# A change to a kernel

A Trainium2 kernel in raw Bass. Each change is traced through the code before it is run; then its result is given, and at the end why.

## The inputs

From the reference program:

~~~python
kernel_name = 'mk_gnn_resnorm_d4_gnn_r16_9bc49c'
~~~

The reference program's inputs, by name, type and shape:

~~~text
x: float32 [3125, 128]
src: int32 [50000]
dst: int32 [50000]
edge_attr_128: float32 [50000, 128]
edge_weight: float32 [50000]
L0_gnn_W1: float32 [128, 128]
L0_gnn_b1: float32 [128]
L0_gnn_W2: float32 [128, 128]
L0_gnn_b2: float32 [128]
L0_gnn_W3: float32 [128, 128]
L0_gnn_b3: float32 [128]
L1_gnn_weight_l: float32 [128, 128]
L1_gnn_weight_r: float32 [128, 128]
L1_gnn_att: float32 [1, 4, 32]
L1_gnn_bias: float32 [128]
L2_gnn_W_f: float32 [384, 128]
L2_gnn_b_f: float32 [128]
L2_gnn_W_s: float32 [384, 128]
L2_gnn_b_s: float32 [128]
L3_gnn_conv_W: float32 [10, 128, 128]
L3_gnn_conv_b: float32 [10, 128]
L3_gnn_ln_g: float32 [10, 128]
L3_gnn_ln_b: float32 [10, 128]
L3_gnn_res_W: float32 [128, 128]
L3_gnn_res_b: float32 [128]
L3_gnn_res_g: float32 [128]
L3_gnn_res_beta: float32 [128]
~~~

## The kernel

This version passes the check below. Parts that the changes do not touch are left out, as marked.

~~~python
import numpy as np
import concourse.bass as bass
from concourse import mybir
F32 = mybir.dt.float32
I32 = mybir.dt.int32
BF16 = mybir.dt.bfloat16
F32R = mybir.dt.float32r
ALU = mybir.AluOpType
ACT = mybir.ActivationFunctionType
AX = mybir.AxisListType
N = 3125
E = 50000
D = 128
T = 125
NS = N // T
# ... lines 16 to 20 left out
ER = T
# ... lines 22 to 24 left out
def wait_alone(eng, c, sem, value):
    eng.wait_ge(sem, value)
    eng.sem_inc(c["ticks"], 1)
class Order:
    def __init__(self, eng, sem):
        self.eng, self.sem, self.n, self.base = eng, sem, 0, 0
    def link(self, ins):
        ins.then_inc(self.sem, 1)
        self.n += 1
        self.eng.wait_ge(self.sem, self.base + self.n)
class Semaphores:
    def __init__(self, nc):
        self.nc, self.taken, self.c, self.stages = nc, [], {}, 0
    def take(self, name):
        self.taken.append(self.nc.alloc_semaphore(name))
        return self.taken[-1]
# ... lines 41 to 49 left out
def dram_scratch(nc):
    return {
        "edges": nc.dram_tensor("edge_list", [E + 128, 4], F32).ap(),
# ... lines 53 to 58 stand in the diff
    }
def constants(g, o, c, ramp_i, ready):
    g.iota(ramp_i, [[1, 640]], base=0, channel_multiplier=0)
    g.iota(c["lane_i"][:, :], [[0, 1]], base=0, channel_multiplier=1)
    g.memset(c["ones"][:, :], 1.0)
    g.memset(c["ident"][:, :], 0.0)
# ... lines 65 to 81 left out
HELD = 2
# ... lines 83 to 88 left out
def edge_lanes(nc, c, d, x_src, x_dst, x_w, x, columns):
    from contextlib import ExitStack
    with ExitStack() as ctx:
        def sb(name, shape, dt=F32):
            return ctx.enter_context(nc.sbuf_tensor(name, shape, dt))
# ... lines 94 to 96 left out
        before = c["h_t"][0:ER, 2 * EC:3 * EC].bitcast(I32)
# ... lines 98 to 149 left out
        (s_ld, s_ls, s_lw, s_pad, s_el, s_st, s_lp, s_thr, s_self, s_mask, s_wp, s_v, s_bl, s_cn, s_sr, s_sz, s_ex, s_sm, s_of, s_sh, s_bg,
         s_lt, s_tab, s_p, s_lx, s_xt, s_xc, s_q, s_k) = (c["sems"].take("lanes_" + n) for n in names)
        s_gl = [c["sems"].take(f"lanes_gathered_{k}") for k in range(GC)]
        s_fix = c["sems"].take("lanes_made_local")
        block = ctx.enter_context(nc.Block(no_gpsimd_drain=True))
        @block.sync
        def _(sp):
# ... lines 157 to 161 left out
            sp.dma_start(d["edges"][E:E + 128, :], pad[:, :]).then_inc(s_st, 16)
            sp.wait_ge(s_el, 1)
            sp.wait_ge(s_wp, 2)
            for r in SPREAD:
                sp.dma_start(d["edges"][0:E, :].rearrange("(p c) w -> p (c w)", p=ER)[r, :], el[r, :, :].rearrange("p c w -> p (c w)")).then_inc(s_st, 16)
        @block.scalar
        def _(act):
            last = (slice(0, ER - 1 - (ER - 1) % 16), slice(ER - 1 - (ER - 1) % 16, ER - 1))
# ... lines 170 to 180 left out
            nc.scalar.activation(el[:, :, 3], qf[:, 0, :], ACT.Copy, scale=float(G)).then_inc(s_wp, 1)
# ... lines 182 to 246 left out
                t = nc.tensor.transpose(p_t[:, s // 4 % GC, s % 4, 0:T], xn[:, s, :], c["ident"][0:T, 0:T])
# ... lines 248 to 256 left out
                    m = nc.tensor.transpose(p_t[:, k, w, :], lanes[:, k, :, w], c["ident"][:, :])
# ... lines 258 to 323 left out
def build_adjacency(nc, c, d, stage, ly):
    from contextlib import ExitStack
    with ExitStack() as ctx:
        def sb(name, shape, dt=F32):
            return ctx.enter_context(nc.sbuf_tensor(name, shape, dt))
# ... lines 329 to 361 left out
         s_af, s_ao, s_t6, s_mb, s_mk, s_d, s_v, s_in, s_rt, s_n, s_t, s_c, s_po, s_of) = (c["sems"].take("build_" + n) for n in names)
        s_st = c["adj_stored"]
        units = [(b, j, u) for b in range(NSP) for j, u in enumerate(UNITS[b])]
        ends = [sum(len(UNITS[k]) for k in range(b + 1)) for b in range(NSP)]
        slot = [(b + NSP - HELD) % 2 for b in range(NSP)]
# ... lines 367 to 410 left out
        def _(dve):
# ... lines 412 to 448 left out
            for n, (b, j, u) in enumerate(units):
# ... lines 450 to 461 left out
                vec.tensor_tensor(cell[:, k, 0:m, :].rearrange("p q (s j) -> p q s j", j=G), marks[:, h % 2, at:at + m, :].unsqueeze(3).to_broadcast([128, m, NS, G]),
                                  members[:, h % 2, at:at + m, :].unsqueeze(2).to_broadcast([128, m, NS, G]), ALU.mult).then_inc(s_oh, 1)
                if n == PLACED_AT:
                    dve.wait_ge(s_xs, 1)
                    vec.tensor_scalar(c["extra_cells"][:, :], xps[:, 0:UO], float(NS * G), float(NS * G * (HELD * GB - 1)), ALU.mult, ALU.add)
                    vec.tensor_scalar(c["extra_column"][:, :], xps[0:1, 0:UO], float(G), float(G * (HELD * GB - 1)), ALU.mult, ALU.add).then_inc(s_xp, 1)
                    vec.tensor_scalar(steps[:, :], c["ramp"][0:1, 0:UO], float(EL), float(EL), ALU.mult, ALU.add).then_inc(s_xv, 1)
                if n == LISTED_AT:
# ... lines 470 to 473 left out
                    vec.tensor_scalar(c["extra_first"][:, :], steps[:, :], float(E), None, ALU.min).then_inc(s_xl, 1)
# ... lines 475 to 490 left out
        def _(pe):
            pe.wait_ge(s_p, 2)
            pe.sem_inc(s_omm, 1)
# ... lines 494 to 531 left out
            nc.tensor.transpose(p_r, c["dinv_n"][:, :], c["ident"][0:T, 0:T]).then_inc(s_t, 1)
        @block.scalar
        def _(act):
            act.sem_inc(s_oc, 1)
# ... lines 536 to 555 left out
            for n, (b, j, u) in enumerate(units):
                act.wait_ge(s_mm, n + 1)
                if b >= 2 and j == 0:
                    act.wait_ge(s_st[slot[b]], b // 2 * 16)
# ... lines 560 to 575 left out
        def _(sp):
# ... lines 577 to 580 left out
            sp.sem_inc(s_of, 16)
            with sp.Fori(lo, hi) as i:
                e0 = sp.value_load(c["extra_first"][0:1, bass.ds(i, 1)], min_val=0, max_val=E)
                sp.dma_start(more[0:EL, bass.ds(i, 1), :].rearrange("p o w -> p (o w)"), d["edges"][bass.ds(e0, EL), :]).then_inc(s_of, 16)
                sp.sem_inc(s_om, 16)
            sp.sem_inc(s_om, 16)
            with sp.Fori(hi, total) as i:
                e0 = sp.value_load(c["extra_first"][0:1, bass.ds(i, 1)], min_val=0, max_val=E)
                sp.dma_start(more[0:EL, bass.ds(i, 1), :].rearrange("p o w -> p (o w)"), d["edges"][bass.ds(e0, EL), :]).then_inc(s_om, 16)
            for b in range(NSP):
                sp.wait_ge(s_blk, b + 1)
                first = ORDER[b] * BW
                sp.dma_start(c["degree_parts"][0:NS, first:first + BW], stage[T:T + 1, slot[b], :, :]).then_inc(s_dg, 16)
                sp.dma_start(d["adj"][ORDER[b]], stage[:, slot[b], :, :]).then_inc(s_st[slot[b]], 16)
            sp.wait_ge(s_dg, NSP * 16)
def shared_tensors(nc):
    def sb(name, shape, dt=F32):
        return nc.alloc_sbuf_tensor(name, shape, dt)
    return {
        "sems": Semaphores(nc),
# ... lines 601 to 608 stand in the diff
    }
CW = 500
COLS = [(k, min(CW, N - k)) for k in range(0, N, CW)]
NB = len(COLS) - 1
EPS = 1e-5
NEG = -float(2 ** 100)
# ... lines 615 to 618 left out
    def sb(name, shape, dt=F32):
        return stack.enter_context(nc.sbuf_tensor(name, shape, dt))
# ... lines 621 to 623 left out
NU = -(-E // 128)
UTL = -(-NU // 128)
FULL = E // 128 - 128 * (UTL - 1)
LAST = E - 128 * (E // 128)
PQ = 4
FILLERS = 6
KP = NU + NS - 1
KP += -KP % 32
NPB = KP // PQ
# ... lines 633 to 638 stand in the diff
        self.nc, self.c, self.d, self.x_src, self.x_dst = nc, c, d, x_src, x_dst
        whole = sb("unit_nodes_i", [128, 2, UTL, 128], I32)
        self.floats = sb("unit_nodes", [128, 2, UTL, 128])
        self.src_i, self.dst_i, self.src_f, self.dst_f = whole[:, 0, :, :], whole[:, 1, :, :], self.floats[:, 0, :, :], self.floats[:, 1, :, :]
        self.lanes = sb("unit_of_lane", [128, UTL])
        self.ends_i = sb("tile_ends_i", [128, NS - 1], I32)
        self.ends = sb("tile_ends", [128, NS - 1])
        self.below = sb("units_below", [128, UTL, NS - 1])
# ... lines 647 to 652 stand in the diff
        self.step = sb("next_lane", [128, 2, 128])
        self.edge = sb("far_lane", [128, 2, 128])
        self.differs = whole.ap().rearrange("p k t e -> p (k t e)")[:, 0:2 * KP].bitcast(F32).rearrange("p (k e) -> p k e", k=2)
        self.breaks = self.work[0:KC, :].rearrange("p (w a e) -> p w a e", w=4, a=4)
        self.broken = self.floats.ap().rearrange("p k t e -> p (k t e)")[0:KC, :].bitcast(BF16).rearrange("k (w a e) -> k w a e", w=4, a=4)
        self.ps = pb("path_psum", [128, 3, 512])
# ... lines 659 to 661 left out
        (self.s_ls, self.s_ld, self.s_pad, self.s_rm, self.s_p, self.s_v, self.s_bl, self.s_cn, self.s_ps, self.s_gr, self.s_pk, self.s_sf, self.s_pr,
         self.s_pd, self.s_dl, self.s_tr, self.s_tc, self.s_st, self.s_sh, self.s_nb, self.s_bm, self.s_bt, self.s_bs, self.s_ba, self.s_bc, self.s_pt) = (
            c["sems"].take("path_" + n) for n in names)
        self.o = None
    def loads(self, act):
        cut, mid = 128 * 128 * (UTL - 1), 128 * (E // 128)
        act.wait_ge(self.s_pad, 1)
        for row, x, sem in ((self.dst_i, self.x_dst, self.s_ld), (self.src_i, self.x_src, self.s_ls)):
            act.dma_start(row[:, 0:UTL - 1, :], x[0:cut].rearrange("(t p e) -> p t e", p=128, e=128)).then_inc(sem, 16)
            act.dma_start(row[0:FULL, UTL - 1, :], x[cut:mid].rearrange("(p e) -> p e", e=128)).then_inc(sem, 16)
# ... lines 672 to 684 stand in the diff
        g.memset(self.dst_i[:, UTL - 1, :], OUTSIDE)
        o.link(g.memset(self.src_i[:, UTL - 1, :], 0))
        pool.sem_inc(self.s_pad, 1)
        o.link(g.iota(self.ends_i[:, :], [[T, NS - 1]], base=T, channel_multiplier=0))
        for t in range(UTL):
# ... lines 690 to 693 left out
        for w, by in enumerate((1, -1)):
# ... lines 695 to 699 left out
        o.link(g.affine_select(out=by_head[:, :], in_=by_head[:, :], compare_op=ALU.is_ge, fill=0.0, base=0,
                               pattern=[[-HF, HEADS]], channel_multiplier=1))
        o.link(g.affine_select(out=by_head[:, :], in_=by_head[:, :], compare_op=ALU.is_ge, fill=0.0, base=HF - 1,
                               pattern=[[HF, HEADS]], channel_multiplier=-1))
        pool.wait_ge(self.s_ls, 48)
        g.tensor_copy(self.src_f[:, :, :], self.src_i[:, :, :]).then_inc(self.s_sf, 1)
    def tensor(self, pe, n):
        nc, c, ps = self.nc, self.c, self.ps
# ... lines 708 to 713 left out
        if n == 3:
            pe.wait_ge(self.s_ps, 1)
            nc.tensor.matmul(ps[:, 1, 0:KP], c["ones"][0:NS - 1, :], self.passed[:, :], start=True, stop=True).then_inc(self.s_gr, 1)
# ... lines 717 to 725 left out
        if n == 7:
            pe.wait_ge(self.s_dl, 2)
            for a in range(4):
                m = nc.tensor.transpose(ps[0:KC, 1, a * 128:(a + 1) * 128], c["pair_dst"][:, a * KC:(a + 1) * KC], c["ident"][:, :])
            m.then_inc(self.s_tr, 1)
            pe.wait_ge(self.s_sh, 1)
            for w, k in enumerate((2, 0)):
                nc.tensor.matmul(ps[:, k, 0:KP], self.step[:, w, :], c["pair_dst"][:, :], start=True, stop=False)
                o, i = ((1, KP), (0, KP - 1)) if w == 0 else ((0, KP - 1), (1, KP))
                m = nc.tensor.matmul(ps[:, k, o[0]:o[1]], self.edge[:, w, :], c["pair_dst"][:, i[0]:i[1]], start=False, stop=True)
            m.then_inc(self.s_nb, 1)
# ... lines 737 to 742 stand in the diff
            m.then_inc(self.s_bt, 1)
        if n == 11:
            pe.wait_ge(self.s_bs, 1)
            pe.wait_ge(self.s_ba, 8)
            for w, e in ((0, 127), (1, 0)):
                for a in range(4):
                    m = nc.tensor.matmul(turned[0:1, w, a, 0:KC], self.breaks[:, 2 + w, a, e:e + 1], c["ident"][0:KC, 0:KC], start=True, stop=True)
            m.then_inc(self.s_pt, 1)
    def vector(self, dve, n):
        c, ps, vec, breaks = self.c, self.ps, self.nc.vector, self.breaks
# ... lines 753 to 761 left out
        if n == 2:
            dve.wait_ge(self.s_cn, 1)
            self.o.link(vec.scalar_tensor_tensor(self.after[:, :], c["lane"][0:NS - 1, 0:1], 1.0, ps[0:NS - 1, 0, 0:1], ALU.add, ALU.add))
            vec.tensor_scalar(self.passed[:, :], c["ramp"][0:NS - 1, 0:KP], self.after[:, 0:1], None, ALU.is_ge).then_inc(self.s_ps, 1)
        if n == 4:
            dve.wait_ge(self.s_gr, 1)
            self.o.link(vec.tensor_tensor(self.unit[:, :], c["ramp"][:, 0:KP], ps[:, 1, 0:KP], ALU.subtract))
            for t in range(UTL):
# ... lines 770 to 783 stand in the diff
            dve.wait_ge(self.s_nb, 1)
            for w, k in enumerate((2, 0)):
# ... lines 786 to 791 stand in the diff
                vec.tensor_tensor_scan(breaks[:, 2, a, :], breaks[:, 0, a, :], breaks[:, 0, a, :], 0.0, ALU.min, ALU.min).then_inc(self.s_ba, 1)
                vec.tensor_tensor_scan(breaks[:, 3, a, ::-1], breaks[:, 1, a, ::-1], breaks[:, 1, a, ::-1], 0.0, ALU.min, ALU.min).then_inc(self.s_ba, 1)
            dve.wait_ge(self.s_ba, 8)
            vec.tensor_copy(self.broken[:, :, :, :], breaks[:, :, :, :]).then_inc(self.s_bc, 1)
        if n == 12:
            dve.wait_ge(self.s_pt, 1)
            vec.tensor_copy(c["lane_passes"][0:1, :, :].rearrange("o w (a k) -> o w a k", a=4), turned[0:1, :, :, 0:KC])
# ... lines 799 to 806 left out
class Layers:
    def __init__(self, nc, c, ctx, tag, weights, vectors, norm, ring=None):
        sb, _ = scope(nc, ctx)
        self.c, self.tag, self.norm, self.weights, self.vectors = c, tag, norm, weights, vectors
        self.held = 0 if ring is None else HELD
        self.L = L = len(weights)
# ... lines 813 to 821 left out
    def take_weights(self):
        self.s_w = self.c["sems"].take(self.tag + "_weights_loaded")
    def take(self):
        self.s_a = [self.c["sems"].take(f"{self.tag}_adjacency_loaded_{k}") for k in range(2)]
    def make_ring(self, nc, ctx):
        sb, _ = scope(nc, ctx)
        self.ring = sb(self.tag + "_adjacency", [128, 2, NS, BW])
        self.take()
        self.s_first = [self.c["sems"].take(f"{self.tag}_first_adjacency_loaded_{k}") for k in range(FIRST_PARTS)]
        self.loads = 0
    def load(self, sp, d, n):
        sp.dma_start(self.ring[:, n % 2, :, :], d["adj"][n % NSP]).then_inc(self.s_a[n % 2], 16)
    def load_layer(self, eng, l):
        eng.dma_start(self.w[:, l, :], self.weights[l]).then_inc(self.s_w, 16)
        for r, v in enumerate(self.vectors):
            eng.dma_start(self.rows[r * self.L + l:r * self.L + l + 1, :], v[l].unsqueeze(0)).then_inc(self.s_w, 16)
# ... lines 838 to 840 left out
    def begin_ring(self, eng, d):
        for k, sem in enumerate(self.s_first):
            part = slice(k * NS // FIRST_PARTS, (k + 1) * NS // FIRST_PARTS)
            eng.dma_start(self.ring[:, 0, part, :], d["adj"][0][:, part, :]).then_inc(sem, 16)
# ... lines 845 to 851 left out
class NormTail:
    def __init__(self, nc, c, ctx, tag, other, work):
        sb, _ = scope(nc, ctx)
# ... lines 855 to 858 left out
        (self.s_t, self.s_c, self.s_sq, self.s_vr, self.s_ln, self.s_dv, self.s_o, self.s_e) = (c["sems"].take(f"{tag}_{n}") for n in (
# ... lines 860 to 892 left out
class NormHead:
    def __init__(self, nc, c, tag):
        self.nc, self.c = nc, c
        (self.s_t, self.s_c, self.s_sq, self.s_vr, self.s_ln, self.s_dv, self.s_o) = (c["sems"].take(f"{tag}_{n}") for n in (
# ... lines 897 to 934 left out
        sb, _ = scope(nc, ctx)
# ... lines 936 to 942 left out
        (self.s_t, self.s_tt, self.s_m, self.s_c, self.s_sq, self.s_v, self.s_ln, self.s_dv, self.s_o) = (c["sems"].take(f"out_{n}") for n in (
            "sum_ready", "tiles_turned", "features_summed", "tiles_centred", "squares_ready", "squares_summed", "log_ready", "deviation_ready", "tiles_scaled"))
        self.s_st = [c["sems"].take(f"out_stored_{k}") for k in range(2)]
# ... lines 946 to 976 left out
        vec = self.nc.vector
# ... lines 978 to 997 left out
class TablesTail:
    def __init__(self, nc, c, d, ctx, norm, weights, rows, room, path):
        sb, _ = scope(nc, ctx)
# ... lines 1001 to 1004 left out
        self.room = room[0:T, 0:NS * D].rearrange("r (s f) -> r s f", s=NS)
        self.s_w, self.s_m, self.s_p, self.s_r, self.s_c = (c["sems"].take("gat_" + n) for n in (
            "weights_loaded", "tiles_multiplied", "parts_ready", "rest_ready", "sources_copied"))
        self.s_st = [c["sems"].take(f"gat_sources_stored_{k}") for k in range(2)]
    def use(self, ps):
        self.target, self.source = ps[0:T, 0, :, :], ps[0:T, 1, :, :]
    def load(self, eng):
        for k, w in enumerate(self.weights):
            eng.dma_start(self.w[:, k * D:(k + 1) * D], w).then_inc(self.s_w, 16)
# ... lines 1014 to 1019 left out
        for t, ps in enumerate((self.target, self.source)):
# ... lines 1021 to 1051 left out
        sb, pb = scope(nc, ctx)
# ... lines 1053 to 1056 left out
        self.ps = pb("identity_psum", [128, 512])
        (self.s_y, self.s_sq, self.s_vr, self.s_ln, self.s_dv, self.s_nm, self.s_o, self.s_x) = (c["sems"].take("identity_" + n) for n in (
            "multiplied", "squares_ready", "variance_ready", "log_ready", "deviation_ready", "normed", "out", "added"))
# ... lines 1060 to 1112 left out
def gcn_layers(nc, c, d, ly, tail, path=None, branch=None, nodes=None, tables=None, head=None):
    from contextlib import ExitStack
    L, tag, norm, w, ring, nv = ly.L, ly.tag, ly.norm, ly.w, ly.ring, ly.nv
    depth = L if branch is None else L - 1
    with ExitStack() as ctx:
        sb, pb = scope(nc, ctx)
# ... lines 1119 to 1138 left out
            c["sems"].take(f"{tag}_{n}") for n in names)
        s_mr, s_lo = c["sems"].take(f"{tag}_mean_weights_ready"), c["sems"].take(f"{tag}_squares_split")
# ... lines 1141 to 1183 left out
            nc.tensor.transpose(vp[:, 0:nv * L], ly.rows[:, :], c["ident"][0:nv * L, 0:nv * L]).then_inc(s_vt, 1)
# ... lines 1185 to 1307 left out
        def _(dve):
# ... lines 1309 to 1312 left out
            if head is None:
                dve.wait_ge(ly.s_w, ly.loads)
# ... lines 1315 to 1317 left out
            if norm:
# ... lines 1319 to 1322 left out
                vec.tensor_tensor(w[:, :, :], w[:, :, :], wm[:, 1, :].unsqueeze(2).to_broadcast([128, L, D]), ALU.subtract).then_inc(s_cs, 1)
                dve.wait_ge(s_vt, 1)
                vec.tensor_copy(vecs[:, :], vp[:, 0:nv * L]).then_inc(s_cs, 1)
            else:
                dve.wait_ge(s_vt, 1)
                vec.tensor_copy(vecs[:, :], vp[:, 0:nv * L]).then_inc(s_vec, 1)
            def scale(l, b):
# ... lines 1330 to 1332 left out
                vec.tensor_tensor(h[l % 2][:, s0:s0 + k, :], hp[0:T, m % 2, 0:k, :],
                                  c["dinv_n"][:, s0:s0 + k].unsqueeze(2).to_broadcast([T, k, D]), ALU.mult).then_inc(s_hs, 1)
            for b in range(NSP):
                if head is not None:
                    if b == 0:
# ... lines 1338 to 1340 left out
                        vec.tensor_tensor(vecs[:, 0:L], vecs[:, 0:L], vp[:, BIAS:BIAS + L], ALU.subtract).then_inc(s_vec, 1)
# ... lines 1342 to 1384 left out
def four(nc, eng, table, b, top):
    return nc.values_load_multi_w_load_instructions(
        table[0:1, b * PQ:(b + 1) * PQ], engines=(eng.engine,), min_val=0, max_val=top,
        skip_runtime_bounds_check_because="a pair's tile is a count of NS - 1 comparisons, its unit the pair's place less that count")[1]
SB = 16
NSB = KP // SB
# ... lines 1391 to 1397 stand in the diff
        sb, pb = scope(nc, ctx)
        HW = HF + 1
        SW = HEADS * HW
        L = PQ * 128
        NL = HEADS * SB
        att_c = sb("att_column", [128, 1])
        att_bd = c["att_by_head"]
        first = sb("superblock_first_node", [T, NSB])
# ... lines 1406 to 1411 stand in the diff
        far = sb("node_distance", [128, PQ, T])
        oh = sb("att_node_onehot", [128, 4, PQ, T])
        low = sb("score_terms_sloped", [128, 2, L])
        u = sb("score_terms", [128, 3, L])
# ... lines 1416 to 1438 left out
        names = ("inputs_loaded", "passes_ready", "att_ready", "first_spread", "first_ready", "sums_cleared", "onehot_t", "distance", "onehot",
                 "terms_sum", "terms_sloped", "terms", "scores", "scores_copied", "scores_turned", "max_so_far", "lane_max", "ends_turned", "ends_copied", "ends_run", "beside",
                 "change", "change_guarded", "side_turned", "side_copied", "left_max", "max", "less_max", "share", "share_spread", "scale",
# ... lines 1442 to 1448 stand in the diff
        def at(i, t):
            s, r = divmod(i - PER_SB - t, PER_SB)
            return s if r == 0 and 0 <= s < NSB else None
        LATE, AHEAD = NPB + 2 - BEHIND, 2
        def sums(b):
# ... lines 1454 to 1477 stand in the diff
                    if s >= 3:
                        sp.wait_ge(s_d, s - 2)
# ... lines 1480 to 1489 stand in the diff
                sp.wait_ge(s_bk[s % 3], 16 * HEADS * (s // 3 + 1))
# ... lines 1491 to 1499 stand in the diff
                    o = p_z[:, b % 2, q * 128:(q + 1) * 128]
                    nc.tensor.matmul(o, xj[:, b % HOLD, q, :], c["ident"][:, :], start=True, stop=False, is_transpose=True)
                    for p in range(PARTS):
                        m = nc.tensor.matmul(o, rows[:, p, bass.ds(tile[q], 1), :].rearrange("r o f -> r (o f)"), oht[:, b % 2, q * 128:(q + 1) * 128],
# ... lines 1504 to 1514 left out
            def turn_scores(s):
# ... lines 1516 to 1518 left out
                nc.tensor.transpose(p_T, sc_e[:, :], c["ident"][:, :]).then_inc(s_T, 1)
            def turn_ends(s):
                pe.wait_ge(s_lt, s + 1)
                nc.tensor.matmul(p_r[:, 0:NL], lane_top[:, 127:128], c["ident"][0:NL, 0:NL], start=True, stop=True)
                nc.tensor.matmul(p_r[:, NL:2 * NL], lane_top[:, 0:1], c["ident"][0:NL, 0:NL], start=True, stop=True).then_inc(s_r, 1)
# ... lines 1524 to 1528 left out
            def weights(s):
# ... lines 1530 to 1533 left out
                if s >= 1:
                    pe.wait_ge(s_wc, PER_SB * s)
                    pe.wait_ge(s_msg, PER_SB * s)
                nc.tensor.transpose(p_w[:, 0:NL], wt[:, :], c["ident"][0:NL, 0:NL]).then_inc(s_w, 1)
# ... lines 1538 to 1543 left out
            def scatter(b):
                pe.wait_ge(s_msg, b + 1)
# ... lines 1546 to 1554 left out
            nc.tensor.matmul(p_x[0:T, 0:NSB], c["ones"][0:1, 0:T], c["pair_dst"][0:1, 0:KP:SB], start=True, stop=True).then_inc(s_fs, 1)
# ... lines 1556 to 1575 left out
        def _(act):
            nc.scalar.preload_act_table_set(LOG_EXP)
            def copy_weights(b):
                act.wait_ge(s_w, b // PER_SB + 1)
                if b >= 1:
                    act.wait_ge(s_msg, b)
# ... lines 1582 to 1602 left out
            def copy_scores(s):
                act.wait_ge(s_s, PER_SB * (s + 1))
# ... lines 1605 to 1619 left out
            def exponents(s):
                act.wait_ge(s_d, s + 1)
                if s >= 1:
                    act.wait_ge(s_w, s)
# ... lines 1624 to 1644 left out
        def _(dve):
# ... lines 1646 to 1650 left out
                i = vec.tensor_copy(passes[:, :, w, :, o:o + SB], c["lane_passes"][0:1, w, :].rearrange("o (s j) -> o s j", j=SB).unsqueeze(2).to_broadcast([1, NSB, HEADS, SB]))
# ... lines 1652 to 1659 left out
            def onehots_t(b):
                dve.wait_ge(s_dr[b % 4], 16 * (b // 4 + 1))
                if b >= 2:
                    dve.wait_ge(s_z, b - 1)
                vec.tensor_scalar(oht[:, b % 2, :], dr[0:T, b % 4, :], c["lane"][0:T, 0:1], None, ALU.is_equal).then_inc(s_oht, 1)
# ... lines 1665 to 1707 left out
            def carried(s):
# ... lines 1709 to 1711 left out
                vec.scalar_tensor_tensor(scale[:, :], p_k, first[:, s:s + 1], others[:, s:s + 1].to_broadcast([T, HEADS]), ALU.mult, ALU.add).then_inc(s_sl, 1)
            def message(b):
                dve.wait_ge(s_wc, b + 1)
                r = b % PER_SB * PQ
                spread = p_w[:, 0:NL].rearrange("p (h j) -> p j h", h=HEADS)[:, r:r + PQ, :]
# ... lines 1717 to 1723 stand in the diff
                if carries:
                    dve.wait_ge(s_sl, s + 1)
                    dve.wait_ge(s_O, PQ * b)
                    for w in range(2):
                        heads = acc[:, w, bass.ds(tile[0], 1), :].rearrange("r o (h f) -> r (o h) f", h=HEADS)
                        vec.tensor_tensor(heads, heads, scale[:, :].unsqueeze(2).to_broadcast([T, HEADS, HW]), ALU.mult).then_inc(s_rs, 1)
# ... lines 1730 to 1737 left out
            for i in range(NPB + BEHIND + 1):
# ... lines 1739 to 1750 left out
                if i > BEHIND:
                    merge(i - BEHIND - 1)
                if at(i, 2) is not None:
                    maxima(at(i, 2))
class Bridge:
    def __init__(self, nc, c, ctx):
        sb, _ = scope(nc, ctx)
# ... lines 1758 to 1765 stand in the diff
        eng.dma_start(self.bias[:, 0:D], b_f.unsqueeze(0).to_broadcast([T, D])).then_inc(self.s_w, 16)
# ... lines 1767 to 1773 stand in the diff
    with ExitStack() as ctx:
        sb, pb = scope(nc, ctx)
        HW, W, NG_ = HF + 1, 2 * D, len(GROUPS)
        near, wide = room
# ... lines 1778 to 1781 left out
        xj = near[:, 0:4 * PQ * W].rearrange("p (k q f) -> p k q f", k=4, q=PQ)
        e_n = sb("edge_features", [128, 4, PQ, D])
        e_t = sb("edge_features_t", [128, 2, PQ * 128])
        dr = sb("gate_node_rows", [128, 4, PQ * 128], BF16)
# ... lines 1786 to 1815 left out
        (s_e, s_sg, s_si, s_y, s_tt, s_t, s_c, s_sq, s_vr, s_l1, s_dv, s_o, s_mt, s_ms, s_sc, s_p0, s_r, s_p1, s_p2) = (
            c["sems"].take("bridge_" + n) for n in names)
        s_st = [c["sems"].take(f"bridge_sources_stored_{k}") for k in range(4)]
# ... lines 1819 to 1821 left out
        (s_w, s_wn, s_cl, s_oh, s_oht, s_eT, s_et, s_z, s_zr, s_ab, s_ex, s_ln, s_sp, s_gt, s_msg, s_A, s_O, s_fin, s_pl, s_fp) = (
            c["sems"].take("gate_" + n) for n in names)
        s_g = [c["sems"].take(f"gate_sources_gathered_{k}") for k in range(4)]
        s_ed = [c["sems"].take(f"gate_edges_loaded_{k}") for k in range(4)]
        s_dr = [c["sems"].take(f"gate_node_rows_loaded_{k}") for k in range(4)]
# ... lines 1827 to 1829 left out
        def store(queue, g):
            s0, n = GROUPS[g]
            queue.wait_ge(s_sc, g + 1)
            for r in SPREAD:
                queue.dma_start(d["p_src"][s0 * T:(s0 + n) * T, :].rearrange("(s r) f -> r s f", r=T)[r, :, :], stage[g % 4][r, 0:n, :]).then_inc(s_st[g % 4], 16)
        @block.gpsimd
# ... lines 1836 to 1841 stand in the diff
                if b >= 4:
# ... lines 1843 to 1849 stand in the diff
                c0, n = SPANS[j]
                pool.wait_ge(s_O, PQ * (DONE[j] + 1))
# ... lines 1852 to 1854 left out
        def _(sp):
            def edges(b):
                k = b % 4
                if b >= 4:
                    sp.wait_ge(s_oht, b - 3)
                sp.dma_start(dr[:, k, :], d["pair_dst"][b * PQ:(b + 1) * PQ, :].rearrange("k e -> (k e)").unsqueeze(0).to_broadcast([128, PQ * 128])
                             ).then_inc(s_dr[k], 16)
# ... lines 1862 to 1864 left out
                for q in range(PQ):
                    sp.dma_start(e_n[:, k, q, :], ea[bass.ds(first[q], 128), :]).then_inc(s_ed[k], 16)
            sp.dma_start(we[:, 0:D], w_f[2 * D:3 * D, :]).then_inc(s_w, 16)
            sp.dma_start(we[:, D:W], w_s[2 * D:3 * D, :]).then_inc(s_w, 16)
# ... lines 1869 to 1876 left out
            sp.wait_ge(ly.s_w, ly.loads)
            for b in range(NPB - 4, NPB):
                sp.wait_ge(s_ed[b % 4], 16 * PQ * (b // 4 + 1))
                sp.wait_ge(s_dr[b % 4], 16 * (b // 4 + 1))
        @block.tensor
        def _(pe):
# ... lines 1883 to 1888 left out
                    m = nc.tensor.transpose(p_t[:, k, 0:T], y[:, g % 2, k, :], c["ident"][0:T, 0:T])
# ... lines 1890 to 1910 left out
            def targets(g):
# ... lines 1912 to 1917 left out
                for k in range(n):
                    m = nc.tensor.matmul(p_tgt[g % 2][:, k, :], c["x_t"][:, (s0 + k) * T:(s0 + k + 1) * T], br.w[:, 0, :], start=True, stop=True)
                m.then_inc(s_mt, 1)
            def transposes(b):
                pe.wait_ge(s_ed[b % 4], 16 * PQ * (b // 4 + 1))
                if b >= 1:
                    pe.wait_ge(s_et, b)
                for q in range(PQ):
# ... lines 1926 to 1932 stand in the diff
                    pe.wait_ge(s_p2, b + 1)
                if b in (1, 2):
                    pe.wait_ge(s_r, NG_ - 2 + b)
                if b >= CORES:
                    pe.wait_ge(s_msg, b - CORES + 1)
# ... lines 1938 to 1944 left out
            def keep_busy(n):
                pe.wait_ge(s_et, NPB)
                for _ in range(n):
                    nc.tensor.matmul(p_e[:, :], rows[:, 0, 0, 0:128], rows[:, 0, 1:3, :].rearrange("r s f -> r (s f)"), start=True, stop=True)
            def scatter(b):
                pe.wait_ge(s_msg, b + 1)
# ... lines 1951 to 1956 left out
            for i in range(NG_ + 2):
# ... lines 1958 to 1961 left out
                if i == 2:
                    pe.wait_ge(br.s_n, 2)
# ... lines 1964 to 2046 left out
        def _(dve):
            vec = nc.vector
            vec.memset(eps[:, :], EPS).then_inc(s_e, 1)
            def normed(g):
# ... lines 2051 to 2058 left out
                vec.tensor_tensor(y[:, g % 2, 0:n, :].rearrange("r s (h f) -> r (s h) f", h=HEADS), a[:, :, :, 0:HF].rearrange("r s h f -> r (s h) f"),
                                  inv[:, g % 2, 0:n, :].rearrange("r s h -> r (s h)").unsqueeze(2).to_broadcast([T, n * HEADS, HF]), ALU.mult).then_inc(s_y, 1)
# ... lines 2061 to 2087 left out
            def copy_places(b):
# ... lines 2089 to 2091 left out
                vec.tensor_copy(places[:, 0:n], c["pair_dst"][:, b * PQ:b * PQ + n]).then_inc(s_pl, 1)
            def onehots(b):
                dve.wait_ge(s_dr[b % 4], 16 * (b // 4 + 1))
                if b >= 2:
                    dve.wait_ge(s_z, b - 1)
                vec.tensor_scalar(oht[:, b % 2, :], dr[0:T, b % 4, :], c["lane"][0:T, 0:1], None, ALU.is_equal).then_inc(s_oht, 1)
# ... lines 2098 to 2101 left out
                vec.tensor_tensor(oh[:, b % 4, :, :], c["ramp"][:, 0:T].unsqueeze(1).to_broadcast([128, PQ, T]),
                                  place.unsqueeze(2).to_broadcast([128, PQ, T]), ALU.is_equal).then_inc(s_oh, 1)
            def add(b):
                dve.wait_ge(s_z, b + 1)
                dve.wait_ge(s_g[b % 4], 16 * PQ * (b // 4 + 1))
                if b >= 2:
                    dve.wait_ge(s_sp, b - 1)
                vec.tensor_tensor(z[:, b % 2, :, :], core_of(b), xj[:, b % 4, :, :], ALU.add).then_inc(s_zr, 1)
            def softplus(b):
                dve.wait_ge(s_ln, b + 1)
                if b >= 1:
                    dve.wait_ge(s_msg, b)
                vec.scalar_tensor_tensor(sp_[:, :, :], z[:, b % 2, :, :], 0.0, core_of(b), ALU.max, ALU.add).then_inc(s_sp, 1)
            def message(b):
# ... lines 2116 to 2119 left out
                vec.tensor_tensor(msg[:, b % 2, :, :], gate_of(b), sp_[:, :, D:W], ALU.mult).then_inc(s_msg, 1)
# ... lines 2121 to 2135 left out
            for i in range(NG_ + 3):
# ... lines 2137 to 2140 left out
                if i == 0:
                    dve.wait_ge(br.s_w, br.LOADS)
                    vec.tensor_scalar(br.w[:, :, 0:D], br.w[:, :, 0:D], -1.0, None, ALU.mult).then_inc(br.s_n, 1)
                    vec.tensor_scalar(br.bias[:, 0:D], br.bias[:, 0:D], -1.0, None, ALU.mult).then_inc(br.s_n, 1)
                if i == 3:
                    dve.wait_ge(br.s_n, 2)
# ... lines 2147 to 2150 left out
                if i == 3:
                    dve.wait_ge(s_w, 32)
# ... lines 2153 to 2181 left out
def graph_network(nc, a, out):
    from contextlib import ExitStack
    c = shared_tensors(nc)
    c["sems"].begin(c)
    d = dram_scratch(nc)
    c["adj_stored"] = [c["sems"].take(f"adjacency_columns_stored_{k}") for k in range(2)]
    c["dinv_loaded"], c["dinv_stored"] = c["sems"].take("dinv_loaded"), c["sems"].take("dinv_stored")
    L = a["L3_gnn_conv_W"].shape[0]
# ... lines 2190 to 2193 left out
    near = middle.enter_context(nc.sbuf_tensor("near_room", [128, PARTS * NS * D // 2], F32))
    rows = near[0:T, :].bitcast(BF16).rearrange("r (p s f) -> r p s f", p=PARTS, s=NS)
    with ExitStack() as held:
        sb, _ = scope(nc, held)
# ... lines 2198 to 2215 left out
        gcn_layers(nc, c, d, ly, norm, path=path, tables=TablesTail(nc, c, d, held, norm, (a["L1_gnn_weight_l"], a["L1_gnn_weight_r"]), rows, near, path))
    c["sems"].end()
    wf, ws = a["L2_gnn_W_f"], a["L2_gnn_W_s"]
    with middle:
        sb, _ = scope(nc, middle)
        wide = sb("wide_room", [128, 2 * NS * HEADS * (HF + 1)])
# ... lines 2222 to 2228 stand in the diff
    c["sems"].end()
    with layers as ctx:
        lz.make_ring(nc, ctx)
        branch = Residual(nc, c, ctx, L)
# ... lines 2233 to 2255 left out
~~~

## The check

Each version is built for the chip and then run in the instruction-level simulator with its race detector on. The run must end, and the outputs must be finite and agree with the reference within bounds. A version can fail by a data race, a semaphore race, a deadlock, NaN or inf, wrong values, a read of memory that it has not written, or a refusal by the build. The simulator fills memory that was never written with NaN and refuses most reads of bytes that still belong to an earlier tile.

## Change 1, to the kernel above

~~~diff
--- before.py
+++ after.py
@@ -53,6 +53,7 @@
         "adj": nc.dram_tensor("adjacency", [NSP, 128, NS, BW], F32).ap(),
         "dinv": nc.dram_tensor("dinv_row", [N], F32).ap(),
         "h_r": nc.dram_tensor("gat_source_rows", [N, D], F32).ap(),
+        "pair_src": nc.dram_tensor("pair_src_lanes", [128, KP], I32).ap(),
         "pair_dst": nc.dram_tensor("pair_dst_rows", [KP, 128], BF16).ap(),
         "breaks": nc.dram_tensor("segment_break_rows", [4, KP, 128], BF16).ap(),
         "p_src": nc.dram_tensor("gate_source_rows", [N, 2 * D], F32).ap(),
@@ -601,8 +602,8 @@
         "ramp": sb("ramp", [128, 640]),
         "lane_i": sb("lane_i", [128, 1], I32), "lane": sb("lane", [128, 1]),
         "ones": sb("ones", [128, 128]), "ident": sb("ident", [128, 128]), "mean_w": sb("mean_w", [128, 128]), "center_w": sb("center_w", [128, 128]),
-        "pair_src": sb("pair_src", [128, KP], I32), "pair_dst": sb("pair_dst_local", [128, KP]),
-        "lane_passes": sb("pair_passes", [1, 2, KP]), "pair_tile": sb("pair_tile", [1, KP], I32), "pair_node": sb("pair_first_node_i", [1, KP], I32), "pair_edge": sb("pair_first_edge", [1, KP], I32),
+        "unit_src": sb("unit_src", [128, KP], I32), "pair_dst": sb("pair_dst_local", [128, KP]),
+        "lane_passes": sb("pair_passes", [1, 2, KP]), "pair_words": sb("pair_words", [65, KP], I32), "pair_node": sb("pair_first_node_i", [1, KP], I32), "pair_edge": sb("pair_first_edge", [1, KP], I32),
         "att_by_head": sb("att_by_head", [128, HEADS]),
         "dinv_n": sb("dinv_nodes", [T, NS]), "dinv_b": sb("dinv_all", [128, N]),
         "x_t": sb("x_t", [128, N]), "h_t": sb("h_t", [128, N]),
@@ -633,6 +634,9 @@
 LAYERS_AT = 20
 KC = KP // 4
 OUTSIDE = 4000
+UNITS_HELD = 48
+UNITS_GATHERED = NU + 1
+LANDED_BEHIND = 6
 class EdgePath:
     def __init__(self, nc, c, d, ctx, x_src, x_dst, room):
         sb, pb = scope(nc, ctx)
@@ -647,6 +651,8 @@
         self.after = sb("pairs_up_to_tile", [NS - 1, 1])
         self.unit, self.shift = (room[:, NS * D + k * KP:NS * D + (k + 1) * KP] for k in range(2))
         self.passed = room[0:NS - 1, NS * D + 2 * KP:NS * D + 3 * KP]
+        self.turns = room[32:33, NS * D + 2 * KP:NS * D + 3 * KP]
+        self.pair_src = self.unit.bitcast(I32)
         self.work = sb("path_work", [128, 16 * 128])
         self.pick = self.work[:, 0:UTL * KP].rearrange("p (t k) -> p t k", t=UTL)
         self.dstt = sb("pair_dst_turned", [KC, 4, 128], BF16)
@@ -672,13 +678,15 @@
             act.dma_start(row[FULL:FULL + 1, UTL - 1, 0:LAST], x[mid:E].unsqueeze(0)).then_inc(sem, 16)
     def stores(self, act, n):
         if n == 9:
+            act.wait_ge(self.s_dl, 2)
+            act.dma_start(self.d["pair_src"], self.pair_src[:, :]).then_inc(self.s_st, 16)
             act.wait_ge(self.s_tc, 1)
             act.dma_start(self.d["pair_dst"].rearrange("(a k) e -> k a e", a=4), self.dstt[:, :, :]).then_inc(self.s_st, 16)
         if n == 11:
             act.wait_ge(self.s_bc, 1)
             act.dma_start(self.d["breaks"].rearrange("w (a k) e -> k w a e", a=4), self.broken[:, :, :, :]).then_inc(self.s_st, 16)
         if n == 13:
-            act.wait_ge(self.s_st, 32)
+            act.wait_ge(self.s_st, 48)
     def pool(self, pool):
         g = self.nc.gpsimd
         o = Order(pool, self.s_p)
@@ -737,6 +745,8 @@
         if n == 9:
             pe.wait_ge(self.s_tc, 1)
             pe.wait_ge(self.s_bm, 2)
+            for t in range(UTL):
+                nc.tensor.transpose(ps[:, 0, t * 128:(t + 1) * 128], self.src_f[:, t, :], c["ident"][:, :])
             for w in range(2):
                 for a in range(4):
                     m = nc.tensor.transpose(turned[:, w, a, :], self.differs[:, w, a * KC:(a + 1) * KC], c["ident"][:, :])
@@ -770,14 +780,19 @@
                 i = vec.tensor_scalar(self.pick[:, t, :], self.unit[:, :], self.lanes[:, t:t + 1], None, ALU.is_equal)
             i.then_inc(self.s_pk, 1)
             vec.tensor_scalar(self.shift[:, :], ps[:, 1, 0:KP], float(T), None, ALU.mult)
-            vec.tensor_copy(c["pair_tile"][:, :], ps[0:1, 1, 0:KP])
+            vec.tensor_copy(c["pair_words"][0:1, :], ps[0:1, 1, 0:KP])
             vec.tensor_scalar(c["pair_node"][:, :], ps[0:1, 1, 0:KP], float(T), None, ALU.mult)
-            self.o.link(vec.tensor_scalar(c["pair_edge"][:, :], self.unit[0:1, :], 128.0, None, ALU.mult))
+            vec.tensor_scalar(c["pair_edge"][:, :], self.unit[0:1, :], 128.0, None, ALU.mult)
+            vec.tensor_scalar(c["pair_words"][64:65, :], self.unit[64:65, :], 1.0 + LANDED_BEHIND, None, ALU.add)
+            self.o.link(vec.tensor_scalar(self.turns[:, :], self.unit[32:33, :], float(UNITS_HELD), None, ALU.is_ge))
+            for k in range(2, (UNITS_GATHERED - 1) // UNITS_HELD + 1):
+                self.o.link(vec.scalar_tensor_tensor(self.turns[:, :], self.unit[32:33, :], float(k * UNITS_HELD), self.turns[:, :], ALU.is_ge, ALU.add))
+            self.o.link(vec.scalar_tensor_tensor(c["pair_words"][32:33, :], self.turns[:, :], -float(UNITS_HELD), self.unit[32:33, :], ALU.mult, ALU.add))
         if n == 6:
             dve.wait_ge(self.s_pd, 1)
             vec.tensor_tensor(c["pair_dst"][:, :], ps[:, 2, 0:KP], self.shift[:, :], ALU.subtract).then_inc(self.s_dl, 1)
             dve.wait_ge(self.s_pr, 1)
-            vec.tensor_copy(c["pair_src"][:, :], ps[:, 0, 0:KP]).then_inc(self.s_dl, 1)
+            vec.tensor_copy(self.pair_src[:, :], ps[:, 0, 0:KP]).then_inc(self.s_dl, 1)
         if n == 8:
             dve.wait_ge(self.s_tr, 1)
             vec.tensor_copy(self.dstt[:, :, :].rearrange("k a e -> k (a e)"), ps[0:KC, 1, :]).then_inc(self.s_tc, 1)
@@ -786,6 +801,7 @@
                 vec.tensor_tensor(self.differs[:, w, :], ps[:, k, 0:KP], c["pair_dst"][:, :], ALU.not_equal).then_inc(self.s_bm, 1)
         if n == 10:
             dve.wait_ge(self.s_bt, 1)
+            vec.tensor_copy(c["unit_src"][:, 0:UNITS_GATHERED], ps[:, 0, 0:UNITS_GATHERED])
             vec.tensor_scalar(breaks[:, 0:2, :, :].rearrange("k w a e -> k w (a e)"), ps[0:KC, 1:3, :], NEG, None, ALU.mult).then_inc(self.s_bs, 1)
             dve.wait_ge(self.s_bs, 1)
             for a in range(4):
@@ -1391,7 +1407,7 @@
 PER_SB = SB // PQ
 BEHIND = PER_SB + 4
 BRIDGE_AT = 30
-HOLD = BEHIND + 6
+HOLD = BEHIND + 3
 def attention(nc, c, d, att, rows, acc, meanwhile):
     from contextlib import ExitStack
     with ExitStack() as ctx:
@@ -1406,6 +1422,7 @@
         others = sb("superblock_other_nodes", [T, NSB])
         breaks = sb("lane_breaks", [NL, 3, 4, 128], BF16)
         passes = sb("lane_passes", [1, NSB, 2, HEADS, SB + 1], BF16)
+        held = sb("unit_rows", [128, UNITS_HELD, D])
         xj = sb("source_rows", [128, HOLD, PQ, D])
         dr = sb("att_node_rows", [128, 4, L], BF16)
         oht = sb("att_node_onehot_t", [T, 2, L], BF16)
@@ -1442,7 +1459,9 @@
                  "weights_by_lane", "weights", "weights_copied", "messages", "pair_sums", "rescaled", "node_sums", "halves_added")
         (s_in, s_ps, s_at, s_fs, s_fr, s_cl, s_oht, s_far, s_oh, s_z, s_lo, s_u, s_s, s_sc, s_T, s_up, s_lt, s_r, s_rc, s_rn, s_bd,
          s_fl, s_dp, s_c, s_cc, s_hf, s_tp, s_d, s_k, s_kk, s_sl, s_x, s_w, s_wc, s_msg, s_A, s_rs, s_O, s_hv) = (c["sems"].take("att_" + n) for n in names)
-        s_g = [c["sems"].take(f"att_sources_gathered_{k}") for k in range(HOLD)]
+        s_gi = c["sems"].take("att_gathers_issued")
+        s_g = [c["sems"].take(f"att_unit_gathered_{k}") for k in range(LANDED_BEHIND + 2)]
+        s_cp = [c["sems"].take(f"att_sources_copied_{k}") for k in range(HOLD)]
         s_dr = [c["sems"].take(f"att_node_rows_loaded_{k}") for k in range(4)]
         s_bk = [c["sems"].take(f"att_breaks_loaded_{k}") for k in range(3)]
         block = ctx.enter_context(nc.Block(no_gpsimd_drain=True))
@@ -1454,24 +1473,43 @@
             return p_z if b >= LATE and (b - LATE) % 2 == 0 else p_a
         @block.gpsimd
         def _(pool):
-            for b in range(NPB):
-                if b >= HOLD:
-                    pool.wait_ge(s_msg, b - HOLD + 1)
-                for q in range(PQ):
-                    pool.indirect_dma_start(xj[:, b % HOLD, q, :], None, d["h_r"],
-                                            bass.IndirectOffsetOnAxis(ap=c["pair_src"][:, b * PQ + q:b * PQ + q + 1], axis=0)).then_inc(s_g[b % HOLD], 16)
-            for b in range(NPB - HOLD, NPB):
-                pool.wait_ge(s_g[b % HOLD], 16 * PQ * (b // HOLD + 1))
+            def landed(u):
+                pool.wait_ge(s_g[u % len(s_g)], 16 * (u // len(s_g) + 1))
+            for u in range(UNITS_GATHERED):
+                if u >= LANDED_BEHIND:
+                    landed(u - LANDED_BEHIND)
+                done = (u + PQ - UNITS_HELD + NS - 1) // PQ - 1
+                if u % PQ == 0 and done >= 0:
+                    pool.wait_ge(s_cp[done % HOLD], 16 * PQ * (done // HOLD + 1))
+                pool.indirect_dma_start(held[:, u % UNITS_HELD, :], None, d["h_r"], bass.IndirectOffsetOnAxis(ap=c["unit_src"][:, u:u + 1], axis=0),
+                                        engine_sem=s_gi).then_inc(s_g[u % len(s_g)], 16)
+            pool.wait_ge(s_gi, UNITS_GATHERED)
+            for u in range(UNITS_GATHERED, UNITS_GATHERED + LANDED_BEHIND):
+                landed(u - LANDED_BEHIND)
+                pool.sem_inc(s_gi, 1)
             for s0, n in GROUPS:
                 pool.wait_ge(s_O, min(NU + s0 + n, KP))
                 nc.gpsimd.tensor_tensor(acc[:, 0, s0:s0 + n, :], acc[:, 0, s0:s0 + n, :], acc[:, 1, s0:s0 + n, :], ALU.add).then_inc(s_hv, 1)
             pool.wait_ge(s_hv, len(GROUPS))
         @block.sync
         def _(sp):
+            def node_rows(b):
+                if b >= 4:
+                    sp.wait_ge(s_oht, b - 3)
+                sp.dma_start(dr[:, b % 4, :], d["pair_dst"][b * PQ:(b + 1) * PQ, :].rearrange("k e -> (k e)").unsqueeze(0).to_broadcast([128, L])
+                             ).then_inc(s_dr[b % 4], 16)
+            def copies(b):
+                slot = four(nc, sp, c["pair_words"][32:33, :], b, UNITS_HELD - 1)
+                last = sp.value_load(c["pair_words"][64:65, b * PQ + PQ - 1:b * PQ + PQ], min_val=1, max_val=UNITS_GATHERED + LANDED_BEHIND)
+                if b >= HOLD:
+                    sp.wait_ge(s_msg, b - HOLD + 1)
+                sp.wait_ge(s_gi, last)
+                for q in range(PQ):
+                    sp.dma_start(xj[:, b % HOLD, q, :], held[:, bass.ds(slot[q], 1), :].rearrange("e o f -> e (o f)")).then_inc(s_cp[b % HOLD], 16)
             with nc.allow_non_contiguous_dma(reason="one value to a partition"):
                 sp.dma_start(att_c[:, :], att.rearrange("o h f -> (h f) o")).then_inc(s_in, 16)
             for b in range(NPB):
-                k, s = b % 4, b // PER_SB
+                s = b // PER_SB
                 if b == BRIDGE_AT:
                     meanwhile(sp)
                 if b % PER_SB == 0:
@@ -1480,10 +1518,12 @@
                     for h in range(HEADS):
                         sp.dma_start(breaks[h * SB:(h + 1) * SB, s % 3, :, :], d["breaks"][:, s * SB:(s + 1) * SB, :].rearrange("w j e -> j w e")
                                      ).then_inc(s_bk[s % 3], 16)
-                if b >= 4:
-                    sp.wait_ge(s_oht, b - 3)
-                sp.dma_start(dr[:, k, :], d["pair_dst"][b * PQ:(b + 1) * PQ, :].rearrange("k e -> (k e)").unsqueeze(0).to_broadcast([128, L])
-                             ).then_inc(s_dr[k], 16)
+                if b == 0:
+                    node_rows(0)
+                    node_rows(1)
+                if b + 2 < NPB:
+                    node_rows(b + 2)
+                copies(b)
             for b in range(NPB - 4, NPB):
                 sp.wait_ge(s_dr[b % 4], 16 * (b // 4 + 1))
             for s in range(NSB - 3, NSB):
@@ -1491,9 +1531,9 @@
         @block.tensor
         def _(pe):
             def terms(b):
-                tile = four(nc, pe, c["pair_tile"], b, NS - 1)
+                tile = four(nc, pe, c["pair_words"][0:1, :], b, NS - 1)
                 pe.wait_ge(s_oht, b + 1)
-                pe.wait_ge(s_g[b % HOLD], 16 * PQ * (b // HOLD + 1))
+                pe.wait_ge(s_cp[b % HOLD], 16 * PQ * (b // HOLD + 1))
                 if b >= 2:
                     pe.wait_ge(s_u, b - 1)
                 for q in range(PQ):
@@ -1717,7 +1757,7 @@
                 vec.tensor_tensor(msg[:, b % 2, :, :, 0:HF], xj[:, b % HOLD, :, :].rearrange("p q (h f) -> p q h f", h=HEADS),
                                   spread.unsqueeze(3).to_broadcast([128, PQ, HEADS, HF]), ALU.mult).then_inc(s_msg, 1)
             def merge(b):
-                tile = four(nc, dve, c["pair_tile"], b, NS - 1)
+                tile = four(nc, dve, c["pair_words"][0:1, :], b, NS - 1)
                 s = b // PER_SB
                 dve.wait_ge(s_A, b + 1)
                 carries = b % PER_SB == 0 and b
@@ -1758,8 +1798,9 @@
         self.w = sb("gate_node_weights", [128, 2, 2 * D])
         self.bias = sb("gate_bias", [T, 2 * D])
         self.att_bias = sb("attention_bias", [128, 1])
+        self.pair_src = sb("gate_pair_src", [128, KP], I32)
         self.s_w, self.s_n = (c["sems"].take("bridge_" + n) for n in ("weights_loaded", "weights_negated"))
-    def load(self, eng, nc, w_f, w_s, b_f, b_s, att_bias):
+    def load(self, eng, nc, w_f, w_s, b_f, b_s, att_bias, pair_src):
         for t in range(2):
             eng.dma_start(self.w[:, t, 0:D], w_f[t * D:(t + 1) * D, :]).then_inc(self.s_w, 16)
             eng.dma_start(self.w[:, t, D:2 * D], w_s[t * D:(t + 1) * D, :]).then_inc(self.s_w, 16)
@@ -1767,7 +1808,8 @@
         eng.dma_start(self.bias[:, D:2 * D], b_s.unsqueeze(0).to_broadcast([T, D])).then_inc(self.s_w, 16)
         with nc.allow_non_contiguous_dma(reason="one value to a partition"):
             eng.dma_start(self.att_bias[:, :], att_bias.unsqueeze(1)).then_inc(self.s_w, 16)
-    LOADS = 16 * 7
+        eng.dma_start(self.pair_src[:, :], pair_src).then_inc(self.s_w, 16)
+    LOADS = 16 * 8
 GROUPS = [(s, min(4, NS - s)) for s in range(0, NS, 4)]
 def bridge_and_gate(nc, c, d, br, acc, rows, ea, w_f, w_s, ly, room):
     from contextlib import ExitStack
@@ -1836,6 +1878,7 @@
         def _(pool):
             pool.wait_ge(s_y, NG_)
             nc.gpsimd.memset(odd[:, :], 0.0).then_inc(s_cl, 1)
+            pool.wait_ge(br.s_w, br.LOADS)
             for k in range(4):
                 pool.wait_ge(s_st[k], 32 * len(range(k, NG_, 4)))
             for b in range(NPB):
@@ -1843,7 +1886,7 @@
                     pool.wait_ge(s_zr, b - 3)
                 for q in range(PQ):
                     pool.indirect_dma_start(xj[:, b % 4, q, :], None, d["p_src"],
-                                            bass.IndirectOffsetOnAxis(ap=c["pair_src"][:, b * PQ + q:b * PQ + q + 1], axis=0)).then_inc(s_g[b % 4], 16)
+                                            bass.IndirectOffsetOnAxis(ap=br.pair_src[:, b * PQ + q:b * PQ + q + 1], axis=0)).then_inc(s_g[b % 4], 16)
             for b in range(NPB - 4, NPB):
                 pool.wait_ge(s_g[b % 4], 16 * PQ * (b // 4 + 1))
             for j in range(NSP - 1):
@@ -1926,7 +1969,7 @@
                     m = nc.tensor.transpose(p_e[:, q * 128:(q + 1) * 128], e_n[:, b % 4, q, :], c["ident"][:, :])
                 m.then_inc(s_eT, 1)
             def core(b):
-                tile = four(nc, pe, c["pair_tile"], b, NS - 1)
+                tile = four(nc, pe, c["pair_words"][0:1, :], b, NS - 1)
                 pe.wait_ge(s_et, b + 1)
                 pe.wait_ge(s_oht, b + 1)
                 if b < NG_:
@@ -2222,7 +2265,7 @@
         acc = wide[0:T, :].rearrange("r (w s f) -> r w s f", w=2, s=NS)
         br = Bridge(nc, c, middle)
         attention(nc, c, d, a["L1_gnn_att"], rows, acc,
-                  lambda sp: br.load(sp, nc, wf, ws, a["L2_gnn_b_f"], a["L2_gnn_b_s"], a["L1_gnn_bias"]))
+                  lambda sp: br.load(sp, nc, wf, ws, a["L2_gnn_b_f"], a["L2_gnn_b_s"], a["L1_gnn_bias"], d["pair_src"]))
         target = sb("gate_target_rows", [T, PARTS, NS, 2 * D], BF16)
         lz.take_weights()
         bridge_and_gate(nc, c, d, br, acc, target, a["edge_attr_128"], wf, ws, lz, (near, wide))
~~~

### Trace

1. The hunks, in order.
- DRAM: new `pair_src` [128, KP] I32.
- Shared SBUF: `pair_src` becomes `unit_src`; `pair_tile` becomes `pair_words` [65, KP], rows 0, 32, 64 used.
- Constants 48, NU + 1, 6.
- EdgePath: `turns` in partition 32 of the columns of `passed`; `self.pair_src` aliases `unit`.
- `stores`: a new DMA on `s_st`, final wait 48.
- PE n == 9: UTL transposes into `ps` bank 0.
- DVE n == 4: writes rows 0, 32, 64; n == 6 writes `self.pair_src`; n == 10 writes `unit_src`.
- HOLD = BEHIND + 3; new `held`; semaphores `s_gi`, `s_g` (8), `s_cp` (HOLD).
- Pool gathers per unit into `held`; SP copies `held` to `xj`; `node_rows` run two ahead.
- PE `terms` waits on `s_cp`; table reads renamed.
- Bridge loads `pair_src`, LOADS 128, gate Pool waits for it.

2. Constants. NU = 391, UTL = 4, NS = 25, KP = 415 padded to 416, NPB = 104, KC = 104, PER_SB = 4, BEHIND = 8, HOLD = 11, UNITS_GATHERED = 392, `len(s_g)` = 8. For pair p, unit = p minus tile count, count in 0..24, so unit lies in [p − 24, p]. For p = 415 the unit is 391 if the count has reached 24, which matches 392 gathered units.

3. DVE n == 4. `unit` is written under `self.o.link`. `turns` sits at partition 32; `passed` covers partitions 0..23, so there is no overlap. `range(2, 391 // 48 + 1)` gives k = 2..8, so `turns` = floor(unit / 48) up to unit 431. Row 32 = unit − 48·turns: unit 0 → 0, 200 → 8, 391 → 7. Both SBUF inputs of each two-input instruction start at partition 32, so quadrants agree; every dependent step is linked. Row 64 = unit + 7. `pair_edge` loses its own link, but the later links follow it on the same engine, and the Trainium skill, "PSUM — Partial Sum Buffer", states that the VectorE queue is strict FIFO.

4. n == 6 overwrites `unit` through its alias. Are the readers of `unit` done? All printed readers are DVE at n == 4, and the last one is linked, so the write follows its completion. The ACT store waits `s_dl >= 2`; the two increments are from one engine and the second is the `pair_src` copy. The `s_st` wait of 48 is the total of three DMAs. Lines 708–713, 717–725 and 753–761, which might read `unit` elsewhere, are left out.

5. The alias lives in `room`, which for the path comes from lines left out. If it is `near`, the `room` view of `TablesTail` is columns 0:NS·D only, below `unit`; `rows` in BF16 spans all of `near`, and its writers are left out. The store now reads these bytes until `s_st` reaches 48 at n == 13, later than any earlier use. Whether a `rows` write waits on that cannot be settled here; `TablesTail` is handed `path`. This stays open.

6. PE n == 9 writes bank 0. Earlier readers of bank 0: DVE n == 2 and n == 6 (covered since PE waited `s_dl >= 2` at n == 7) and DVE n == 8 `not_equal` with k = 0, covered by `pe.wait_ge(self.s_bm, 2)`. `src_f` is written by Pool with `s_sf`; the wait on it is in left-out lines, and n == 6 already reads bank 0 made from the sources. Shape: 4·128 = 512 fp32, one bank. `turned`: DVE n == 10 reads `ps[0:KC, 1:3, :]`, banks 1 and 2, so bank 0 is free. `s_bt` is attached to the last matmul, and matmuls complete in program order per the Trainium skill, "TensorE: Matmul & The Clock Gate". DVE copies columns 0:392, all written. PE n == 11 writes `turned` after `s_bs`, which follows the copy. Values: column t·128 + p is unit t·128 + p, partition e its edge; unit 391 is padding with source 0 from the memset, a valid row.

7. Pool ring. Gather u waits `landed(u − 6)`: u = 6 waits `s_g[0] >= 16`; u = 14 waits `s_g[0] >= 32`. Gather 8 reuses `s_g[0]` after the wait at u = 6, so one DMA is in flight per semaphore. `done = (u − 20) // 4 − 1`: u = 24 gives 0, u = 48 gives 6, u = 388 gives 91. At u = 48, units 48..51 overwrite units 0..3, whose last reader is pair 27 at most, block 6. All earlier blocks were waited at u = 24, 28, …. At u = 388: overwrites 340..343, last pair 367, block 91. The overwrite is covered exactly.

8. Can `s_cp` waits be met by a later block's increments? Block b + 11 on the same semaphore needs `s_msg >= b + 1`, which follows PE `terms(b)` and its wait. For Pool: done = 0 at u = 24; block 11's last pair 47 has unit at least 23, so it needs `s_gi >= 30`, gathers beyond u = 24. In general block done + 11 has unit ≥ 4·done + 23, needing 4·done + 30 issues, while Pool waits at u = 4·done + 24. The later block cannot start before Pool's wait passes.

9. SP waits `s_gi >= unit + 7`. Count unit + 7 means gather unit + 6 was issued, after `landed(unit)`; earlier units landed in earlier waits. Tail: Pool waits 392, then six increments after `landed(386..391)`, reaching 398 = 391 + 7, within `max_val` 398. The `sem_inc`s follow the wait on 392, so values have one source. What `engine_sem` signals, the Trainium skill does not say; any signal from that instruction follows the waits before it.

10. Deadlock between Pool and SP? Pool at u = 4·done + 24 needs block done, whose last unit ≤ 4·done + 3, needing 4·done + 10 issued gathers. Already issued: no cycle.

11. HOLD = 11. `copies(b)` needs `message(b − 11)`. DVE runs `merge(i − 9)`, so `message` is near i − 8, and it needs only blocks up to about b − 3. `node_rows(b + 2)` waits `s_oht >= b − 1`; `onehots_t(b − 2)` needs `s_z >= b − 3`, with copies up to b − 4 issued. The breaks wait `s_d >= s − 2` concerns older blocks. The exact loop offsets are left out; the printed ones leave a margin.

12. The copies are dynamic reads of `held`: with `bass.ds(slot[q], 1)` and bounds 0..47. At run time the slot is concrete, written and landed by step 9, not yet overwritten by step 7. Copies all finish: PE waits every `s_cp` value. Register loads start at partitions 32 and 64 and are written in an earlier block. `message(b)` reads `xj` after `s_wc`, downstream of `terms(b)`.

13. Space: `held` adds 48·512 = 24,576 B; `xj` drops 3·2,048 = 6,144 B; `gate_pair_src` adds 1,664 B. Net about 20 KB in attention; the total cannot be formed. Semaphores rise by 1 + 8 + 11 − 14 = 6.

14. Bridge: eight DMAs, 128 in total; the Pool and DVE waits use the full total. The DRAM `pair_src` store is complete by `s_st >= 48` in the earlier block.

15. No printed line gives a fault. Open risks: space, the store from `room` (step 5), the handling of the register-valued wait. The riskiest new access is the gather overwriting `held`, closed by `pool.wait_ge(s_cp[done % HOLD], 16 * PQ * (done // HOLD + 1))`, with the read closed by `sp.wait_ge(s_gi, last)`. The forecast is a pass.

Verdict before the run: it passes the check (chance of passing: 62 in 100).

### Result

The version passed the check. It also gave the right result on a Trainium2 chip.

## Why change 1 passed

A near version failed with a semaphore race:

~~~text
SemaphoreRace: SP (I-62950) waits for semaphore $142 att_gathers_issued >= 356, which can be met by Pool (I-7346) (incremented it to 353), Pool (I-7350) (incremented it to 354), Pool (I-7354) (incremented it to 355), Pool (I-7358) (incremented it to 356) and also by Pool (I-7346) (incremented it to 353), Pool (I-7350) (incremented it to 354), Pool (I-7513) (incremented it to 393), Pool (I-7515) (incremented it to 394): on hardware the wait may pass after either.
~~~

From that version to this one:

~~~diff
--- before.py
+++ after.py
@@ -1484,4 +1484,5 @@
                 pool.indirect_dma_start(held[:, u % UNITS_HELD, :], None, d["h_r"], bass.IndirectOffsetOnAxis(ap=c["unit_src"][:, u:u + 1], axis=0),
                                         engine_sem=s_gi).then_inc(s_g[u % len(s_g)], 16)
+            pool.wait_ge(s_gi, UNITS_GATHERED)
             for u in range(UNITS_GATHERED, UNITS_GATHERED + LANDED_BEHIND):
                 landed(u - LANDED_BEHIND)
~~~

The weakest place is `s_gi`, which has two kinds of increment: 392 from the gathers through `engine_sem=s_gi`, and six from `pool.sem_inc(s_gi, 1)` in the tail. SP's `sp.wait_ge(s_gi, last)` treats a count of unit + 7 as proof that `landed(unit)` passed. Each value of the count has one source only if the six tail increments come after all 392 gather increments.

The near version lacks `pool.wait_ge(s_gi, UNITS_GATHERED)`. Its message shows SP's wait for 356 met either by gather increments 353 to 356, or by 353, 354 and the increments to 393 and 394, which by their values are the first two `sem_inc`s. `landed()` waits on `s_g` and orders nothing on `s_gi`.

The deciding rule comes from the message: a wait must not be satisfiable by different sets of increments. The Trainium skill, "PSUM — Partial Sum Buffer", is consistent with the two kinds mixing: a sequencer instruction waits only until earlier instructions are dispatched, not until they complete. With the added wait, the count reaches 392 before any `sem_inc`, then climbs to 398.

No chip run of the near version is shown, so harm there is not established. The ring overwrite in `held` is closed by the `s_cp[done % HOLD]` wait: u = 388 gives done = 91, covering pair 367.

The trace in hindsight. Step 9 decided it: it named the wait on 392 ahead of the six `sem_inc`s, the line the near version lacks. Steps 7 and 8 closed the ring. Step 15 ranked the `held` overwrite as riskiest and did not name that tail wait. Steps 4, 5, 6 and 11 rested on left-out lines, step 9 on the reading that each gather adds one to `s_gi` through `engine_sem`, which the counts in the message fit. The pass settles, for these inputs, the doubts left open: the space total of step 13, the store from `room` in step 5, the loop offsets with HOLD = 11, and the register-valued wait.

To carry over. When one semaphore counts both instruction-attached increments and plain `sem_inc`s from the same engine, check for each wait that every `sem_inc` it does not count is ordered after the increments it counts, as a wait for the full attached count does here, or after the wait itself. A wait on another semaphore, as in `landed()` here, need not order them.
